# A change to a kernel

A Trainium2 kernel in Tile for eight cores. Each change is traced through the code before it is run; then its result is given, and at the end why.

## The inputs

From the reference program:

~~~python
kernel_name = 'mk_xattn_ffn_d1_seqx_r4_beda4d'
~~~

The reference program's inputs, by name, type and shape, before any split over the cores:

~~~text
x: bfloat16 [4, 512, 512]
ctx_1024: bfloat16 [4, 512, 256]
fside_BxSx2_0: bfloat16 [4, 512, 2]
L0_xattn_Wq: bfloat16 [512, 512]
L0_xattn_Wkv: bfloat16 [256, 1024]
L0_xattn_Wout: bfloat16 [512, 512]
L0_xattn_bout: bfloat16 [512]
L0_ffn_w1: bfloat16 [2048, 512]
L0_ffn_w2: bfloat16 [512, 2048]
L0_ffn_gamma: bfloat16 [512]
~~~

## The kernel

This version passes the check below.

~~~python
from contextlib import ExitStack
import ml_dtypes
import numpy as np
import concourse.bass as bass
import concourse.tile as tile
from concourse import mybir
from concourse.libnrt import PhysicalAddress, get_dma_mask_from_physical
F32 = mybir.dt.float32
F16 = mybir.dt.float16
BF = mybir.dt.bfloat16
ALU = mybir.AluOpType
ACT = mybir.ActivationFunctionType
AX = mybir.AxisListType
ENG = mybir.EngineType
MAGIC = 12582912.0
LIMIT = 240.0 * 240.0
GROUPS = [list(range(8))]
def input_shard_spec():
    b = ("core_a", "core_b")
    e = ("core_a", "core_b", "hbm")
    return {
        "x": (b, "hbm", None),
        "ctx_1024": (b, None, None),
        "fside_BxSx2_0": (b, None, None),
        "L0_ffn_w1": (e, None),
        "L0_ffn_w2": (None, e),
    }
def _consts():
    row = np.arange(128)
    bf = ml_dtypes.bfloat16
    f32c = np.zeros((128, 32), np.float32)
    f32c[:, 0:8] = np.tile(10000.0 ** (-np.arange(4) / 4.0) / (2 * np.pi), 2)[None, :]
    f32c[:, 8:12] = (row // 16 % 4)[:, None] == np.arange(4)[None, :]
    f32c[:, 12:20] = (row // 16)[:, None] == np.arange(8)[None, :]
    f32c[:, 20] = 1e-11
    sel = np.zeros((16, 2, 128), np.float32)
    d = row % 16
    sel[8 + d // 2, 0, row] = 1.0
    sel[d // 2, 1, row] = np.where(d % 2 == 0, -1.0, 1.0)
    return np.eye(128).astype(bf), f32c, sel.reshape(16, 256).astype(bf)
def kernel(tc, ins, outs):
    nc = tc.nc
    x, ctx, pos = ins["x"], ins["ctx_1024"], ins["fside_BxSx2_0"]
    Wq, Wkv, Wout = ins["L0_xattn_Wq"], ins["L0_xattn_Wkv"], ins["L0_xattn_Wout"]
    bout, w1, w2, gamma = ins["L0_xattn_bout"], ins["L0_ffn_w1"], ins["L0_ffn_w2"], ins["L0_ffn_gamma"]
    out = outs[0]
    identc, f32c, selc = _consts()
    seld = nc.inline_tensor(selc, name="selc")
    identd = nc.inline_tensor(identc, name="identc")
    f32d = nc.inline_tensor(f32c, name="f32c")
    V, P, S, T = nc.vector, nc.gpsimd, nc.scalar, nc.tensor
    with (
        tc.tile_pool(name="sb", bufs=1) as sb,
        tc.tile_pool(name="wk", bufs=2) as wk,
        tc.psum_pool(name="psq", bufs=2) as psq,
        tc.psum_pool(name="psu", bufs=1) as psu,
        tc.psum_pool(name="psm", bufs=1) as psm,
        ExitStack() as order_,
    ):
        every = {ENG.Activation, ENG.Pool, ENG.SP, ENG.DVE, ENG.PE}
        order_.enter_context(tc.manual_schedule(engines=every))
        def sbt(shape, dt, name):
            return sb.tile(shape, dt, name=name)
        once = {}
        def sb1(shape, dt, name):
            if name not in once:
                once[name] = sbt(shape, dt, name)
            return once[name]
        M = psm.tile([128, 512], F32, name="M")
        MK = [psm.tile([128, 512], F32, name=f"MK{i}") for i in range(2)]
        Ub = psu.tile([128, 512], F32, name="Ub")
        def mh(i, dt, n):
            return M[:, 256 * i : 256 * i + 256].bitcast(dt)[:, 0:n]
        ident = sbt([128, 128], BF, "ident")
        ident16 = sbt([128, 128], F16, "ident16")
        cst = sbt([128, 32], F32, "cst")
        sel = sbt([16, 256], BF, "sel")
        pos6 = sbt([128, 6, 2], BF, "pos6")
        xt = sbt([128, 2, 512], BF, "xt")
        ct = sbt([128, 4, 256], BF, "ct")
        wq = [sbt([128, 4, 256], BF, f"wq{i}") for i in range(2)]
        wk_ = [sbt([128, 2, 256], BF, f"wk_{i}") for i in range(2)]
        wv = sbt([128, 2, 512], BF, "wv")
        wo = sbt([128, 4, 512], BF, "wo")
        w1s = sbt([128, 2, 512], BF, "w1s")
        w2s = sbt([128, 4, 256], BF, "w2s")
        gam = sbt([128, 512], BF, "gam")
        bob = sbt([128, 512], BF, "bob")
        xb = sbt([128, 2, 512], BF, "xb")
        wkvv = Wkv.rearrange("(c p) f -> p c f", p=128)
        wqv = Wq.rearrange("(c p) f -> p c f", p=128)
        pid = S.partition_id()
        S.dma_start(out=pos6[:, 4:6, :], in_=pos[0, bass.ds((pid % 2) * 256, 256), :].rearrange("(p t) c -> p t c", t=2))
        D = nc.sync.dma_start
        D(out=xt[:], in_=x[0].rearrange("(p t) f -> p t f", t=2))
        D(out=cst[:], in_=f32d[:, :])
        D(out=pos6[:, 0:4, :], in_=pos[0].rearrange("(p t) c -> p t c", t=4))
        D(out=ct[:], in_=ctx[0].rearrange("(p t) f -> p t f", t=4))
        D(out=ident[:], in_=identd[:, :])
        D(out=sel[:], in_=seld[:, :])
        D(out=wk_[0][:], in_=wkvv[:, :, 0:256])
        D(out=wq[0][:], in_=wqv[:, :, 0:256])
        D(out=wv[:], in_=wkvv[:, :, 512:1024])
        D(out=wk_[1][:], in_=wkvv[:, :, 256:512])
        D(out=wq[1][:], in_=wqv[:, :, 256:512])
        D(out=w1s[:], in_=w1.rearrange("(c p) f -> p c f", p=128))
        D(out=w2s[:], in_=w2.rearrange("(c p) f -> p c f", p=128))
        D(out=wo[:], in_=Wout.rearrange("(c p) f -> p c f", p=128))
        D(out=bob[:], in_=bout[:].partition_broadcast(128))
        D(out=gam[:], in_=gamma[:].partition_broadcast(128))
        one = sbt([128, 1], F32, "one")
        blk = sbt([128, 8], BF, "blk")
        junk = sbt([128, 512], BF, "junk")
        vaug = sbt([128, 4, 32, 18], BF, "vaug")
        onesf = sbt([128, 128], F32, "onesf")
        maskb = sbt([128, 8, 128], BF, "maskb")
        warm = sbt([128, 512], BF, "warm")
        V.memset(warm[:], 0.0)
        V.memset(one[:], 0.0)
        V.memset(vaug[:, :, :, 16], 1.0)
        V.memset(onesf[:], 1.0)
        S.activation(junk[:, 0:1], one[:], ACT.Sin)
        for _ in range(8):
            T.matmul(Ub[:], lhsT=warm[:, 0:128], rhs=warm[:], start=True, stop=True)
        st = sbt([128, 2, 6], F32, "st")
        mv = sbt([128, 2, 2], F32, "mv")
        I32 = mybir.dt.int32
        def rsqrt_steps(y, hv, var, eps):
            tmp = sb1([128, 2], F32, "rsqrt")[:, 0 : y.free_size()]
            yield V.tensor_scalar(hv, var, eps, 0.5, ALU.add, ALU.mult)
            yield V.tensor_scalar(y.bitcast(I32), hv.bitcast(I32), -0.5, float(0x5F3759DF - 2**22), ALU.mult, ALU.add)
            for _ in range(2):
                yield V.tensor_tensor(tmp, y, y, ALU.mult)
                yield V.tensor_tensor(tmp, tmp, hv, ALU.mult)
                yield V.scalar_tensor_tensor(y, tmp, 1.5, y, ALU.subtract, ALU.mult)
        def rsqrt(*a):
            for _ in rsqrt_steps(*a):
                pass
        hv = sbt([128, 2], F32, "hv")
        ys = sbt([128, 2], F32, "ys")
        xc = sbt([128, 2, 512], BF, "xc")
        for t in range(2):
            V.bn_stats(st[:, t, :], xt[:, t, :])
        for t in range(2):
            V.bn_aggr(mv[:, t, :], st[:, t, :])
        turns = sbt([128, 6, 2, 8], F32, "turns")
        rnd = sbt([128, 96], F32, "rnd")
        tab = sbt([128, 6, 16], BF, "tab")
        V.tensor_tensor(turns[:, :, 0, :].rearrange("p t (c j) -> p t c j", c=2), pos6[:].unsqueeze(3).to_broadcast([128, 6, 2, 4]),
                        cst[:, 0:8].rearrange("p (c j) -> p c j", c=2).unsqueeze(1).to_broadcast([128, 6, 2, 4]), ALU.mult)
        V.tensor_scalar(turns[:, :, 1, :], turns[:, :, 0, :], 0.25, None, ALU.add)
        tf = turns[:].rearrange("p t s d -> p (t s d)")
        V.tensor_scalar(rnd[:], tf, MAGIC, MAGIC, ALU.add, ALU.subtract)
        V.tensor_tensor(rnd[:], tf, rnd[:], ALU.subtract)
        rstd = rsqrt_steps(ys[:], hv[:], mv[:, :, 1], 1e-5)
        wks = [sbt([128, 2, 128], BF, "wks0")]
        wqs = [sbt([128, 4, 128], BF, "wqs0")]
        def swap(dst, src, g0, g1):
            a, b = 128 * (g0 % 2), 128 * (g0 % 2) + 128 * (g1 - g0)
            for i in range(2):
                P.tensor_copy(dst[g0 // 2][:, :, a + i : b : 2], src[g0 // 2][:, :, a + 1 - i : b : 2])
        kTa = sbt([128, 4, 512], BF, "kTa")
        qTa = sbt([128, 4, 256], BF, "qTa")
        qma = sbt([128, 32, 256], BF, "qma")
        kT = [kTa[:, g, :] for g in range(4)]
        qT = [qTa[:, g, :] for g in range(4)]
        qm = [qma[:, 8 * g : 8 * g + 8, :] for g in range(4)]
        def mul(nm, g, p, tb, s, n):
            hold[nm, g, s] = wk.tile([128, n], BF, name=f"m{nm}{s}")
            V.tensor_tensor(hold[nm, g, s][:], p, tb[:, s, :], ALU.mult)
        def kp(g, s):
            w = (wk_, wks)[s][g // 2]
            for c in range(2):
                T.matmul(MK[s][:], lhsT=w[:, c, 128 * (g % 2) : 128 * (g % 2) + 128], rhs=cT[:, c, :], start=c == 0, stop=c == 1)
        def km(g, s):
            mul("k", g, MK[s][:], tabk, s, 512)
        def ka(g):
            V.tensor_tensor(kT[g], hold["k", g, 0][:], hold["k", g, 1][:], ALU.add)
        def qp(g, s):
            w = (wq, wqs)[s][g // 2]
            for c in range(4):
                T.matmul(M[:, 256 * s : 256 * s + 256], lhsT=w[:, c, 128 * (g % 2) : 128 * (g % 2) + 128], rhs=xT[:, c, :], start=c == 0, stop=c == 3)
        def qm_(g, s):
            mul("q", g, M[:, 256 * s : 256 * s + 256], tabq, s, 256)
        def qa(g):
            V.tensor_tensor(qT[g], hold["q", g, 0][:], hold["q", g, 1][:], ALU.add)
        def mask(g, t, h0=0, h1=8, E=V):
            E.tensor_tensor(qm[g][:, h0:h1, 128 * t : 128 * t + 128],
                            qT[g][:, 128 * t : 128 * t + 128].unsqueeze(1).to_broadcast([128, h1 - h0, 128]), maskb[:, h0:h1, :], ALU.mult)
        hold, vps = {}, {}
        pairs = [i ^ 1 for i in range(32)]
        def kpc(g, c):
            T.matmul(MK[0][:], lhsT=wk_[g // 2][:, c, 128 * (g % 2) : 128 * (g % 2) + 128], rhs=cT[:, c, :], start=c == 0, stop=c == 1)
        def qpc(g, c0, c1):
            for c in range(c0, c1):
                T.matmul(M[:, 0:256], lhsT=wq[g // 2][:, c, 128 * (g % 2) : 128 * (g % 2) + 128], rhs=xT[:, c, :], start=c == 0, stop=c == 3)
        def kmul(g, s):
            mul("k", g, MK[0][:], tabk, s, 512)
        def qmul(g, s):
            mul("q", g, M[:, 0:256], tabq, s, 256)
        def shuf(nm, g, n):
            hold[nm, g, 2] = wk.tile([128, n], BF, name=f"m{nm}2")
            V.stream_shuffle(hold[nm, g, 2][:].bitcast(I32), hold[nm, g, 1][:].bitcast(I32), pairs)
        def sub(nm, g, dst):
            V.tensor_tensor(dst[g], hold[nm, g, 0][:], hold[nm, g, 2][:], ALU.subtract)
        def vp(t, a):
            for c in range(2):
                T.matmul(a, lhsT=cT[:, c, 128 * t : 128 * t + 128], rhs=wv[:, c, :], start=c == 0, stop=c == 1)
            vps[t] = a
        def vev(t, E):
            E(vaug[:, t, :, 0:16], vps[t].rearrange("p (h d) -> p h d", d=16))
        Lt, Pt, U = {}, {}, {}
        order = [(0, 0), (1, 0), (0, 1), (1, 1), (0, 2), (0, 3), (1, 2), (1, 3)]
        steps = [(t, g, kt) for t, g in order for kt in range(4)]
        def qk(s):
            t, g, kt = steps[s]
            L = psq.tile([128, 2, 512], F32, name="L")
            for i in range(2):
                T.matmul(L[:, i, :], lhsT=kT[g][:, 128 * kt : 128 * kt + 128],
                         rhs=qm[g][:, 4 * i : 4 * i + 4, 128 * t : 128 * t + 128], start=True, stop=True)
            Lt[s] = L
        def ex(s):
            p = wk.tile([128, 8, 128], BF, name="Pt", bufs=3)
            S.activation(p[:].rearrange("p h q -> p (h q)"), Lt[s][:].rearrange("p a b -> p (a b)"), ACT.Exp, scale=0.25)
            Pt[s] = p
        def av(s):
            t, g, kt = steps[s]
            if kt == 0:
                U[t, g] = (MK[1], Ub)[s // 4 % 2][:, 0:136].rearrange("p (h d) -> p h d", d=17)
            for h in range(8):
                T.matmul(U[t, g][:, h, :], lhsT=Pt[s][:, h, :], rhs=vaug[:, kt, 8 * g + h, 0:17],
                         start=(kt == 0 and h == 0), stop=kt == 3, skip_group_check=True)
        an = sbt([128, 2, 512], BF, "an")
        aT = sbt([128, 4, 256], BF, "aT")
        def norm(t, g):
            u = U[t, g]
            rc = wk.tile([128, 8], F32, name="rc")
            V.reciprocal(rc[:], u[:, :, 16])
            V.tensor_tensor(an[:, t, 128 * g : 128 * g + 128].rearrange("p (h d) -> p h d", d=16), u[:, :, 0:16],
                            rc[:].unsqueeze(2).to_broadcast([128, 8, 16]), ALU.mult)
        def atr(t, g0, g1):
            if (t, g0) == (1, 3):
                pt = Ub[:, 272:336].bitcast(BF).rearrange("p (g q) -> p g q", g=1)
            else:
                pt = mh(1, BF, 128 * (g1 - g0)).rearrange("p (g q) -> p g q", q=128)
            for g in range(g0, g1):
                T.transpose(pt[:, g - g0, :], an[:, t, 128 * g : 128 * g + 128], ident[:])
            hold["a"] = pt
        def aev(t, g0, g1):
            V.tensor_copy(aT[:, g0:g1, 128 * t : 128 * t + 128], hold["a"])
        sqk = sbt([128, 4, 512], BF, "sqk")
        sqq = sbt([128, 4, 256], BF, "sqq")
        flag = sbt([1, 1], mybir.dt.int32, "flag")
        def sq(g):
            P.tensor_tensor(sqk[:, g, :], kT[g], kT[g], ALU.mult)
            P.tensor_tensor(sqq[:, g, :], qT[g], qT[g], ALU.mult)
        mx = sbt([128, 2], BF, "mx")
        mx2 = sbt([1, 2], F32, "mx2")
        def bound(i):
            if type(i) is tuple:
                for g in i:
                    for t in range(6):
                        src = sqk[:, g, 128 * t : 128 * t + 128] if t < 4 else sqq[:, g, 128 * (t - 4) : 128 * (t - 3)]
                        o = 32 * t + 8 * g
                        T.matmul(M[:, o : o + 8], lhsT=src, rhs=blk[:], start=True, stop=True)
            elif i == 1:
                V.tensor_reduce(mx[:, 0:1], M[:, 0:128], AX.X, ALU.max)
                V.tensor_reduce(mx[:, 1:2], M[:, 128:192], AX.X, ALU.max)
            elif i == 2:
                pt = mh(0, BF, 256)
                for j in range(2):
                    T.transpose(pt[0:1, 128 * j : 128 * j + 128], mx[:, j : j + 1], ident[:])
            else:
                V.tensor_reduce(mx2[:], mh(0, BF, 256)[0:1, :].rearrange("p (j q) -> p j q", j=2), AX.X, ALU.max)
                V.tensor_scalar(flag[:], mx2[:, 0:1], mx2[:, 1:2], LIMIT, ALU.mult, ALU.is_le)
        def with_max():
            fq = wk.tile([128, 256], BF, name="fq")
            fk = wk.tile([128, 512], BF, name="fk")
            fv = wk.tile([128, 4, 16], BF, name="fv")
            with tc.For_i(0, 32, 1) as h:
                V.tensor_copy(fq[:], qma[:, bass.ds(h, 1), :].rearrange("p o q -> p (o q)"))
                V.tensor_copy(fk[:], kTa[:, bass.ds(h // 8, 1), :].rearrange("p o k -> p (o k)"))
                V.tensor_copy(fv[:], vaug[:, :, bass.ds(h, 1), 0:16].rearrange("p k o d -> p k (o d)"))
                for t in range(2):
                    l = MK[0]
                    T.matmul(l[:], lhsT=fq[:, 128 * t : 128 * t + 128], rhs=fk[:], start=True, stop=True)
                    nm = wk.tile([128, 1], F32, name="fnm")
                    sm = wk.tile([128, 1], F32, name="fsm")
                    rs = wk.tile([128, 1], F32, name="frs")
                    V.tensor_reduce(nm[:], l[:], AX.X, ALU.max)
                    V.tensor_scalar(nm[:], nm[:], -0.25, None, ALU.mult)
                    p = wk.tile([128, 512], BF, name="fp")
                    pT = wk.tile([128, 512], BF, name="fpT")
                    S.activation(p[:], l[:], ACT.Exp, bias=nm[:], scale=0.25, accum_out=sm[:])
                    pt = MK[1][:].bitcast(BF)[:, 0:512]
                    for k in range(4):
                        T.transpose(pt[:, 128 * k : 128 * k + 128], p[:, 128 * k : 128 * k + 128], ident[:])
                    V.tensor_copy(pT[:], pt)
                    u = M[:, 0:16]
                    for k in range(4):
                        T.matmul(u, lhsT=pT[:, 128 * k : 128 * k + 128], rhs=fv[:, k, :], start=k == 0, stop=k == 3)
                    V.reciprocal(rs[:], sm[:])
                    V.tensor_scalar(an[:, t, bass.ds(h * 16, 16)], u, rs[:], None, ALU.mult)
        W = {}
        ab = sbt([128, 2], F32, "ab")
        def wsum(i):
            w = (w1s if i == 0 else w2s)[:].rearrange("p a b -> p (a b)")
            V.tensor_reduce(ab[:, i : i + 1], w, AX.X, ALU.add, apply_absolute_value=True)
        def wgather():
            aball = sbt([128, 8, 2], F32, "aball")
            with tc.collective(replica_groups=GROUPS, shared_outs=[aball[:]], sems=1) as cc:
                (recv,) = cc.sems
                inc = cc.remote_dma_broadcast_einops(aball[:], ab[:], remote_sem=recv, repeat="R p f -> S p R f")
                cc.wait_inc(recv, inc, acquire=[aball[:]])
            W["aball"] = aball
        mean = sbt([128, 2], F32, "mean")
        mean127 = sbt([128, 2], F32, "mean127")
        sc = sbt([128, 2], F32, "sc")
        lim = sbt([128, 2, 2], F32, "lim")
        part = sbt([128, 2], F32, "part")
        def wpart():
            V.tensor_reduce(part[:], W["aball"][:].rearrange("p r f -> p f r"), AX.X, ALU.add)
        def wtot():
            T.matmul(M[:, 0:2], lhsT=onesf[:], rhs=part[:], start=True, stop=True)
        def wscale():
            V.tensor_scalar(mean[:], M[:, 0:2], 1.0 / (2048 * 512), 1e-5, ALU.mult, ALU.max)
            V.reciprocal(sc[:], mean[:])
            for j, f in enumerate((1.25, -1.25)):
                V.tensor_scalar(lim[:, j, :], mean[:], f, None, ALU.mult)
            V.tensor_scalar(mean127[:], mean[:], 1.0 / 127.0, None, ALU.mult)
        def wclip(i):
            w = (w1s if i == 0 else w2s)[:].rearrange("p a b -> p (a b)")
            W["c", i] = wk.tile([128, 1024], BF, name="wc")
            V.tensor_scalar(W["c", i][:], w, lim[:, 0, i : i + 1], lim[:, 1, i : i + 1], ALU.min, ALU.max)
        def wround(i):
            W["r", i] = wk.tile([128, 1024], F16, name="wr")
            V.tensor_scalar(W["r", i][:], W["c", i][:], sc[:, i : i + 1], 1536.0, ALU.mult, ALU.add)
            W["t", i] = sbt([128, 1024], BF, f"wt{i}")
        def wtr(i, h):
            pt = M[:, 0:256].bitcast(F16)
            r = W["r", i]
            for j in range(4):
                if i == 0:
                    c, o = 2 * h + j // 2, j % 2
                    src = r[:, 512 * o + 128 * c : 512 * o + 128 * c + 128]
                else:
                    src = r[:, 256 * j + 128 * h : 256 * j + 128 * h + 128]
                T.transpose(pt[:, 128 * j : 128 * j + 128], src, ident16[:])
        def wev(i, h):
            pt = M[:, 0:256].bitcast(F16)
            V.tensor_scalar(W["t", i][:, 512 * h : 512 * h + 512], pt, 1536.0, None, ALU.subtract)
        def wsend(i):
            ev = sbt([128, 8, 1024], BF, f"wt{i}all")
            with tc.collective(replica_groups=GROUPS, shared_outs=[ev[:]], sems=1) as cc:
                (recv,) = cc.sems
                inc = cc.remote_dma_broadcast_einops(ev[:], W["t", i][:], remote_sem=recv, repeat="R p f -> S p R f")
                cc.wait_inc(recv, inc, acquire=[ev[:]])
            W["all", i] = ev
        y2 = [sbt([128, 512], BF, f"y2{t}") for t in range(2)]
        F = {}
        def wouta(t):
            a = MK[t][:]
            T.matmul(a[:], lhsT=ident[:], rhs=xb[:, t, :], start=True, stop=False)
            F["y1p", t] = a
        def woutb(t, g):
            T.matmul(F["y1p", t][:], lhsT=aT[:, g, 128 * t : 128 * t + 128], rhs=wo[:, g, :], start=False, stop=g == 3 or (t, g) == (1, 2), skip_group_check=(t, g) == (1, 3))
        def ln2a(t):
            a = F["y1p", t]
            F["y1", t] = sb1([128, 512], F32, f"y1_{t}")
            s6 = sb1([128, 6], F32, f"s6{t}")
            m2 = sb1([128, 2], F32, f"m2v{t}")
            lv = sb1([128, 1], F32, f"lv{t}")
            sinv = sb1([128, 1], F32, f"sinv{t}")
            V.bn_stats(s6[:], a[:])
            V.bn_aggr(m2[:], s6[:])
            F["ln", t] = m2, lv, sinv
        def ln2s(t):
            m2, lv, sinv = F["ln", t]
            S.activation(lv[:], m2[:, 1:2], ACT.Ln, bias=cst[:, 20:21], scale=1.0 + 1e-6)
            S.activation(sinv[:], lv[:], ACT.Exp, scale=-0.5)
        def ln2g(t):
            a, m2 = F["y1p", t], F["ln", t][0]
            gz = sb1([128, 512], F32, f"gz{t}")
            am = sb1([128, 1], F32, f"am{t}")
            V.scalar_tensor_tensor(gz[:], a[:], m2[:, 0:1], gam[:], ALU.subtract, ALU.mult)
            V.tensor_reduce(am[:], gz[:], AX.X, ALU.max, apply_absolute_value=True)
            F["gz", t] = gz, am
        def ln2r(t):
            (gz, am), sinv = F["gz", t], F["ln", t][2]
            A = sb1([128, 1], F32, f"A{t}")
            rA = sb1([128, 1], F32, f"rA{t}")
            dq = sb1([128, 1], F32, f"dq{t}")
            V.tensor_scalar(A[:], am[:], sinv[:], 1e-5, ALU.mult, ALU.max)
            V.reciprocal(rA[:], A[:])
            V.scalar_tensor_tensor(rA[:], rA[:], 127.0, sinv[:], ALU.mult, ALU.mult)
            F["A", t] = A, rA, dq
        def ln2q(t):
            gz, (A, rA, dq) = F["gz", t][0], F["A", t]
            zq = sb1([128, 512], F16, f"zq{t}")
            V.tensor_scalar(zq[:], gz[:], rA[:], 1536.0, ALU.mult, ALU.add)
            V.tensor_scalar(dq[:], A[:], mean127[:, 0:1], None, ALU.mult)
            F["zq", t], F["dq", t] = zq, dq
        def y1keep(t):
            S.copy(F["y1", t][:], F["y1p", t])
        def ztr(t):
            F["zp", t] = mh(1, F16, 512).rearrange("p (c q) -> p c q", c=4)
            for c in range(4):
                T.transpose(F["zp", t][:, c, :], F["zq", t][:, 128 * c : 128 * c + 128], ident16[:])
        def zev(t):
            zT = sb1([128, 4, 128], BF, f"zT{t}")
            V.tensor_scalar(zT[:], F["zp", t], 1536.0, None, ALU.subtract)
            F["zT", t] = zT
            F["hh", t] = sb1([128, 2048], BF, f"hh{t}")
            F["hm", t] = sb1([128, 4], F32, f"hm{t}")
            F["hq", t] = sb1([128, 2048], F16, f"hq{t}")
            F["hT", t] = sb1([128, 16, 128], BF, f"hT{t}")
        def ffn1(t, b, c0=0, c1=4):
            w1v = W["all", 0][:].rearrange("p r (c o) -> p r c o", c=4)
            if b % 2 == 0 and ("hp", t, b // 2) not in F:
                F["hp", t, b // 2] = psq.tile([128, 2, 512], F32, name="hp", tag="L")
            for c in range(c0, c1):
                T.matmul(F["hp", t, b // 2][:, b % 2, :], lhsT=F["zT", t][:, c, :], rhs=w1v[:, 2 * b : 2 * b + 2, c, :], start=c == 0, stop=c == 3)
        def hpiece(t, b):
            return F["hh", t][:, 512 * b : 512 * b + 512]
        def gelu(t, b):
            S.activation(hpiece(t, b), F["hp", t, b // 2][:, b % 2, :], ACT.Gelu, scale=F["dq", t][:])
        def hred(t, i):
            V.tensor_reduce(F["hm", t][:, i : i + 1], hpiece(t, i), AX.X, ALU.max, apply_absolute_value=True)
        def hscale(t):
            hm = F["hm", t]
            A2 = sbt([128, 1], F32, f"A2{t}")
            rA2 = sbt([128, 1], F32, f"rA2{t}")
            dq2 = sbt([128, 1], F32, f"dq2{t}")
            V.tensor_reduce(A2[:], hm[:], AX.X, ALU.max)
            V.tensor_scalar(A2[:], A2[:], 1.0 / 127.0, 1e-5 / 127.0, ALU.mult, ALU.max)
            V.reciprocal(rA2[:], A2[:])
            for b in range(4):
                V.tensor_scalar(F["hq", t][:, 512 * b : 512 * b + 512], hpiece(t, b), rA2[:], 1536.0, ALU.mult, ALU.add)
            V.tensor_scalar(dq2[:], A2[:], mean[:, 1:2], None, ALU.mult)
            F["dq2", t] = dq2
        def htr(t, j):
            pt = F["pth", t, j] = MK[j][:].bitcast(F16).rearrange("p (c q) -> p c q", q=128)
            for c in range(8):
                o = 128 * (8 * j + c)
                T.transpose(pt[:, c, :], F["hq", t][:, o : o + 128], ident16[:])
        def hev(t, j, c0=0, c1=8):
            src, dst = F["pth", t, j][:, c0:c1, :], F["hT", t][:, 8 * j + c0 : 8 * j + c1, :]
            if j == 0:
                S.activation(dst, src, ACT.Copy, bias=-1536.0)
            else:
                V.tensor_scalar(dst, src, 1536.0, None, ALU.subtract)
        def ffn2(acc, t, c0, c1, lo=0, hi=512):
            w2v = W["all", 1][:].rearrange("p r (c o) -> p r c o", c=2)
            for i in range(c0, c1):
                c = (i + 8) % 16
                T.matmul(acc, lhsT=F["hT", t][:, c, :], rhs=w2v[:, c // 2, c % 2, lo:hi], start=i == 0, stop=i == 15)
        def yout(acc, t, lo=0, hi=512):
            V.scalar_tensor_tensor(y2[t][:, lo:hi], acc, F["dq2", t][:], F["y1", t][:, lo:hi], ALU.mult, ALU.add)
        pieces = [(0, 0, 256), (0, 256, 512), (1, 0, 256), (1, 256, 512)]
        gall = [sbt([128, 8, hi - lo], BF, f"gall{i}") for i, (t, lo, hi) in enumerate(pieces)]
        def to_rank0(arm):
            base = arm.logical - arm.logical % 8
            pas = [p for p in map(PhysicalAddress.from_phys, range(arm.pa.phys // 8 * 8, arm.pa.phys // 8 * 8 + 8))]
            rank = {p.to_logical() - base: p for p in pas}
            return arm.logical % 8, rank, lambda r: get_dma_mask_from_physical(rank[r].phys, rank[0].phys)
        ov = out[:].flatten_outer_dims().rearrange("(r p t) f -> p r t f", r=8, t=2)
        def send(cc, i):
            t, lo, hi = pieces[i]
            whole, slot, src = gall[i][:], lambda r: gall[i][:, r, :], y2[t][:, lo:hi]
            for arm in tc.SwitchCoreId([ENG.Pool], n=128):
                me, rank, mask = to_rank0(arm)
                if me == 0:
                    cc.wait_entry_barrier(synchronizes=[whole])
                    cc.wait_inc(cc.sems[i], sum(mask(r).bit_count() for r in range(1, 8)), acquire=[whole])
                else:
                    cc.remote_dma(slot(me), src, remote_sem=cc.sems[i], pid=rank[0].pnc, routing_id=rank[0].rid, dma_engine_mask=mask(me))
        vc = V.tensor_copy
        P.tensor_copy(maskb[:], cst[:, 12:20].unsqueeze(2).to_broadcast([128, 8, 128]))
        swap(wks, wk_, 0, 1)
        swap(wqs, wq, 0, 1)
        P.tensor_copy(blk[:], cst[:, 12:20])
        P.tensor_copy(ident16[:], ident[:])
        for t in range(2):
            P.tensor_tensor(xb[:, t, :], xt[:, t, :], bob[:], ALU.add)
        cT = sbt([128, 2, 512], BF, "cT")
        xT = sbt([128, 4, 256], BF, "xT")
        tabT = sbt([16, 6, 128], BF, "tabT")
        tabk = sbt([128, 2, 512], BF, "tabk")
        tabq = sbt([128, 2, 256], BF, "tabq")
        tabr = sbt([128, 2, 16], BF, "tabr")
        ptk = psq.tile([128, 2, 512], F32, name="ptab", tag="L")
        pc = psq.tile([128, 2, 512], F32, name="ptc", tag="L")
        px = Ub[:].bitcast(BF).rearrange("p (t c q) -> p t c q", t=2, c=4)
        pcb = pc[:].bitcast(BF)
        ptt = M[:].bitcast(BF)[0:16, 0:768].rearrange("p (t k) -> p t k", t=6)
        ptq = pc[:, :, 256:512]
        S.activation(tab[:].rearrange("p t d -> p (t d)"), rnd[:], ACT.Sin, scale=2 * np.pi)
        for c in range(2):
            for t in range(4):
                T.transpose(pcb[:, c, 128 * t : 128 * t + 128], ct[:, t, 128 * c : 128 * c + 128], ident[:])
        for t in range(4):
            T.transpose(ptt[:, t, :], tab[:, t, :], ident[:])
        S.copy(tabT[:, 0:4, :], ptt[:, 0:4, :])
        for c in range(2):
            vc(cT[:, c, :], pcb[:, c, 0:512])
            next(rstd)
        for t in range(2):
            V.tensor_scalar(xc[:, t, :], xt[:, t, :], mv[:, t, 0:1], None, ALU.subtract)
            next(rstd)
        kp(0, 0)
        for s in range(2):
            T.matmul(ptk[:, s, :], lhsT=sel[:, 128 * s : 128 * s + 128], rhs=tabT[:, 0:4, :], start=True, stop=True)
        for s in range(2):
            S.copy(tabk[:, s, :], ptk[:, s, :])
        for t in range(2):
            for c in range(4):
                T.transpose(px[:, t, c, :], xc[:, t, 128 * c : 128 * c + 128], ident[:])
        for _ in rstd:
            pass
        for t in range(2):
            V.tensor_scalar(tabr[:, t, :], tab[:, 4 + t, :], ys[:, t : t + 1], None, ALU.mult)
        kp(0, 1)
        for t in range(2):
            T.transpose(ptt[:, 4 + t, :], tabr[:, t, :], ident[:])
        vc(xT[:, :, 0:128], px[:, 0])
        vc(xT[:, :, 128:256], px[:, 1])
        S.copy(tabT[:, 4:6, :], ptt[:, 4:6, :])
        va = psq.tile([128, 2, 512], F32, name="va", tag="L")
        vp(0, va[:, 0, :])
        km(0, 0)
        km(0, 1)
        for s in range(2):
            T.matmul(ptq[:, s, :], lhsT=sel[:, 128 * s : 128 * s + 128], rhs=tabT[:, 4:6, :], start=True, stop=True)
        qp(0, 0)
        qp(0, 1)
        vp(1, va[:, 1, :])
        S.copy(tabq[:], ptq)
        S.preload_act_table_set("natural_log_exp_and_others")
        ka(0)
        for s in range(2):
            qm_(0, s)
        qa(0)
        mask(0, 0, 0, 4)
        mask(0, 0, 4, 8)
        for t in range(2):
            vp(2 + t, MK[t][:])
            vev(t, S.copy)
        qk(0)
        qk(1)
        for t in range(2, 4):
            vev(t, S.copy)
        qpc(1, 0, 4)
        mask(0, 1)
        def chain(g, k, q, m0, m1):
            return [*((k + c, L(kpc, g, c)) for c in range(2)), (k + 2, L(kmul, g, 0)), (k + 2, L(kmul, g, 1)), (k + 3, L(shuf, "k", g, 512)), (k + 3, L(sub, "k", g, kT)),
                    (q, L(qpc, g, 0, 2)), (q + 1, L(qpc, g, 2, 4)), (q + 2, L(qmul, g, 0)), (q + 2, L(qmul, g, 1)), (q + 3, L(shuf, "q", g, 256)), (q + 3, L(sub, "q", g, qT)),
                    (m0, L(mask, g, 0)), (m1, L(mask, g, 1, 0, 8, P)), (m1 + 1, L(sq, g))]
        L = lambda f, *a: (lambda: f(*a))
        work = [
            (0, L(kpc, 1, 0)), (0, L(qmul, 1, 0)), (0, L(qmul, 1, 1)), (0, L(shuf, "q", 1, 256)), (0, L(sub, "q", 1, qT)),
            (1, L(kpc, 1, 1)), (1, L(kmul, 1, 0)), (1, L(kmul, 1, 1)), (2, L(shuf, "k", 1, 512)), (2, L(sub, "k", 1, kT)),
            (3, L(mask, 1, 0)),
            *chain(2, 4, 6, 10, 12),
            (3, L(wsum, 0)), (5, L(norm, *order[0])), (5, L(wsum, 1)), (5, wgather), (4, L(mask, 1, 1, 0, 8, P)),
            (9, L(norm, *order[1])), (10, L(sq, 0)),
            (13, L(norm, *order[2])), (17, L(norm, *order[3])),
            *chain(3, 8, 10, 13, 16), (13, L(sq, 1)),
            (14, wpart), (15, wtot), (15, wscale), (15, L(wclip, 0)), (15, L(wround, 0)), (16, L(wclip, 1)), (16, L(wround, 1)),
            (13, L(wouta, 0)), (14, L(atr, 0, 0, 2)), (14, L(aev, 0, 0, 2)), (16, L(woutb, 0, 0)), (17, L(woutb, 0, 1)),
            (18, L(wtr, 0, 0)), (18, L(wev, 0, 0)), (19, L(wtr, 0, 1)), (19, L(wev, 0, 1)), (19, L(wsend, 0)),
            (20, L(wtr, 1, 0)), (20, L(wev, 1, 0)), (21, L(wtr, 1, 1)), (21, L(wev, 1, 1)), (21, L(wsend, 1)),
            (18, L(atr, 1, 0, 2)), (18, L(aev, 1, 0, 2)),
            (20, L(norm, *order[4])), (21, L(atr, 0, 2, 3)), (21, L(aev, 0, 2, 3)),
            (22, L(bound, (0, 1))), (23, L(bound, (2, 3))), (23, L(bound, 1)), (24, L(norm, *order[5])), (24, L(woutb, 0, 2)),
            (25, L(atr, 0, 3, 4)), (25, L(aev, 0, 3, 4)), (25, L(bound, 2)), (25, L(bound, 3)), (26, L(woutb, 0, 3)), (26, L(ln2a, 0)), (27, L(ln2g, 0)),
            (28, L(norm, *order[6])), (29, L(ln2r, 0)), (29, L(ln2q, 0)), (29, L(wouta, 1)), (29, L(woutb, 1, 0)),
            (29, L(atr, 1, 2, 3)), (29, L(aev, 1, 2, 3)), (30, L(woutb, 1, 1)), (30, L(ztr, 0)), (30, L(zev, 0)), (31, L(woutb, 1, 2)),
        ]
        for s in range(32):
            if s == 29:
                ln2s(0)
            ex(s)
            if s + 2 < 32:
                qk(s + 2)
            av(s)
            for at, f in work:
                if at == s:
                    f()
        for g_ in gall:
            P.memset(g_[:], 0.0)
        norm(1, 3)
        y1keep(0)
        ffn1(0, 0)
        safe = nc.values_load(flag[:], min_val=0, max_val=1)
        with tc.If(safe == 0, preferred_fallthrough_block=False):
            with_max()
            for t in range(2):
                atr(t, 0, 3 + (t == 0))
                aev(t, 0, 3 + (t == 0))
                wouta(t)
                for g in range(3 + (t == 0)):
                    woutb(t, g)
            ln2a(0)
            ln2s(0)
            ln2g(0)
            ln2r(0)
            ln2q(0)
            y1keep(0)
            ztr(0)
            zev(0)
            ffn1(0, 0)
        with tc.collective(replica_groups=GROUPS, shared_outs=[g_[:] for g_ in gall], sems=4) as cc:
            atr(1, 3, 4)
            aev(1, 3, 4)
            ffn1(0, 1, 0, 2)
            woutb(1, 3)
            ffn1(0, 1, 2, 4)
            ln2a(1)
            ln2s(1)
            S.activation(junk[:, 0:1], one[:], ACT.Gelu)
            for b in range(2, 4):
                ffn1(0, b)
            ln2g(1)
            y1keep(1)
            for b in range(4):
                gelu(0, b)
            ln2r(1)
            ln2q(1)
            ztr(1)
            zev(1)
            for b in range(4):
                hred(0, b)
            hscale(0)
            for j in range(2):
                for b in range(2 * j, 2 * j + 2):
                    ffn1(1, b)
                for b in range(2 * j, 2 * j + 2):
                    gelu(1, b)
            for b in range(3):
                hred(1, b)
            for j in (1, 0):
                htr(0, j)
            hev(0, 1, 0, 4)
            hev(0, 1, 4, 8)
            hev(0, 0, 0, 4)
            hev(0, 0, 4, 8)
            hred(1, 3)
            hscale(1)
            ffn2(Ub[:], 0, 0, 16)
            yout(Ub[:], 0)
            send(cc, 0)
            send(cc, 1)
            for j in (1, 0):
                htr(1, j)
            hev(1, 1, 0, 4)
            hev(1, 1, 4, 8)
            hev(1, 0, 0, 4)
            hev(1, 0, 4, 8)
            acc = [M[:, 0:256], psq.tile([128, 256], F32, name="acc", tag="L")[:]]
            for h in range(2):
                ffn2(acc[h], 1, 0, 16, 256 * h, 256 * h + 256)
                yout(acc[h], 1, 256 * h, 256 * h + 256)
                send(cc, 2 + h)
        for i, (t, lo, hi) in enumerate(pieces):
            if lo == 0 and t == 0:
                D(out=ov[:, 0, 0], in_=y2[0][:])
            elif t == 1:
                D(out=ov[:, 0, 1, lo:hi], in_=y2[1][:, lo:hi])
            D(out=ov[:, 1:8, t, lo:hi], in_=gall[i][:, 1:8])
~~~

## The check

Each version is built for the chip and then run in the instruction-level simulator with its race detector on. The run must end, and the outputs must be finite and agree with the reference within bounds. A version can fail by a data race, a semaphore race, a deadlock, NaN or inf, wrong values, a read of memory that it has not written, or a refusal by the build. The simulator fills memory that was never written with NaN and refuses most reads of bytes that still belong to an earlier tile. Tile gives a tile its slot at its first write; tiles of one tag take their slots in the order in which the code first writes them, while other ready work may be reordered; a deadlock over slots is found when the kernel is built.

## Change 1, to the kernel above

~~~diff
--- before.py
+++ after.py
@@ -303,9 +303,17 @@
                     V.tensor_scalar(an[:, t, bass.ds(h * 16, 16)], u, rs[:], None, ALU.mult)
         W = {}
         ab = sbt([128, 2], F32, "ab")
+        I16 = mybir.dt.int16
+        wab = sbt([128, 2, 1024], BF, "wab")
+        ones2 = sbt([128, 1], BF, "ones2")
+        def wabs(i):
+            w = (w1s if i == 0 else w2s)[:].rearrange("p a b -> p (a b)")
+            V.tensor_scalar(wab[:, i, :].bitcast(I16), w.bitcast(I16), 0x7FFF, None, ALU.bitwise_and)
         def wsum(i):
-            w = (w1s if i == 0 else w2s)[:].rearrange("p a b -> p (a b)")
-            V.tensor_reduce(ab[:, i : i + 1], w, AX.X, ALU.add, apply_absolute_value=True)
+            for j in range(8):
+                T.matmul(M[:, 480 + i : 481 + i], lhsT=wab[:, i, 128 * j : 128 * j + 128], rhs=ones2[:], start=j == 0, stop=j == 7)
+        def wkeep():
+            V.tensor_copy(ab[:], M[:, 480:482])
         def wgather():
             aball = sbt([128, 8, 2], F32, "aball")
             with tc.collective(replica_groups=GROUPS, shared_outs=[aball[:]], sems=1) as cc:
@@ -480,6 +488,7 @@
         swap(wqs, wq, 0, 1)
         P.tensor_copy(blk[:], cst[:, 12:20])
         P.tensor_copy(ident16[:], ident[:])
+        P.memset(ones2[:], 1.0)
         for t in range(2):
             P.tensor_tensor(xb[:, t, :], xt[:, t, :], bob[:], ALU.add)
         cT = sbt([128, 2, 512], BF, "cT")
@@ -551,30 +560,32 @@
             vev(t, S.copy)
         qpc(1, 0, 4)
         mask(0, 1)
-        def chain(g, k, q, m0, m1):
-            return [*((k + c, L(kpc, g, c)) for c in range(2)), (k + 2, L(kmul, g, 0)), (k + 2, L(kmul, g, 1)), (k + 3, L(shuf, "k", g, 512)), (k + 3, L(sub, "k", g, kT)),
-                    (q, L(qpc, g, 0, 2)), (q + 1, L(qpc, g, 2, 4)), (q + 2, L(qmul, g, 0)), (q + 2, L(qmul, g, 1)), (q + 3, L(shuf, "q", g, 256)), (q + 3, L(sub, "q", g, qT)),
-                    (m0, L(mask, g, 0)), (m1, L(mask, g, 1, 0, 8, P)), (m1 + 1, L(sq, g))]
         L = lambda f, *a: (lambda: f(*a))
+        def rope(nm, g):
+            f, n, dst = (kmul, 512, kT) if nm == "k" else (qmul, 256, qT)
+            f(g, 1)
+            f(g, 0)
+            shuf(nm, g, n)
+            sub(nm, g, dst)
+        N = lambda i: L(norm, *order[i])
         work = [
-            (0, L(kpc, 1, 0)), (0, L(qmul, 1, 0)), (0, L(qmul, 1, 1)), (0, L(shuf, "q", 1, 256)), (0, L(sub, "q", 1, qT)),
-            (1, L(kpc, 1, 1)), (1, L(kmul, 1, 0)), (1, L(kmul, 1, 1)), (2, L(shuf, "k", 1, 512)), (2, L(sub, "k", 1, kT)),
-            (3, L(mask, 1, 0)),
-            *chain(2, 4, 6, 10, 12),
-            (3, L(wsum, 0)), (5, L(norm, *order[0])), (5, L(wsum, 1)), (5, wgather), (4, L(mask, 1, 1, 0, 8, P)),
-            (9, L(norm, *order[1])), (10, L(sq, 0)),
-            (13, L(norm, *order[2])), (17, L(norm, *order[3])),
-            *chain(3, 8, 10, 13, 16), (13, L(sq, 1)),
-            (14, wpart), (15, wtot), (15, wscale), (15, L(wclip, 0)), (15, L(wround, 0)), (16, L(wclip, 1)), (16, L(wround, 1)),
-            (13, L(wouta, 0)), (14, L(atr, 0, 0, 2)), (14, L(aev, 0, 0, 2)), (16, L(woutb, 0, 0)), (17, L(woutb, 0, 1)),
-            (18, L(wtr, 0, 0)), (18, L(wev, 0, 0)), (19, L(wtr, 0, 1)), (19, L(wev, 0, 1)), (19, L(wsend, 0)),
-            (20, L(wtr, 1, 0)), (20, L(wev, 1, 0)), (21, L(wtr, 1, 1)), (21, L(wev, 1, 1)), (21, L(wsend, 1)),
-            (18, L(atr, 1, 0, 2)), (18, L(aev, 1, 0, 2)),
-            (20, L(norm, *order[4])), (21, L(atr, 0, 2, 3)), (21, L(aev, 0, 2, 3)),
-            (22, L(bound, (0, 1))), (23, L(bound, (2, 3))), (23, L(bound, 1)), (24, L(norm, *order[5])), (24, L(woutb, 0, 2)),
-            (25, L(atr, 0, 3, 4)), (25, L(aev, 0, 3, 4)), (25, L(bound, 2)), (25, L(bound, 3)), (26, L(woutb, 0, 3)), (26, L(ln2a, 0)), (27, L(ln2g, 0)),
-            (28, L(norm, *order[6])), (29, L(ln2r, 0)), (29, L(ln2q, 0)), (29, L(wouta, 1)), (29, L(woutb, 1, 0)),
-            (29, L(atr, 1, 2, 3)), (29, L(aev, 1, 2, 3)), (30, L(woutb, 1, 1)), (30, L(ztr, 0)), (30, L(zev, 0)), (31, L(woutb, 1, 2)),
+            (0, L(kpc, 1, 0)), (0, L(rope, "q", 1)),
+            (1, L(kpc, 1, 1)), (1, L(rope, "k", 1)), (1, L(wabs, 0)), (1, L(wabs, 1)),
+            (3, L(wsum, 0)), (3, L(mask, 1, 0)), (3, L(mask, 1, 1, 0, 8, P)), (3, N(0)),
+            (4, L(kpc, 2, 0)), (4, L(wsum, 1)), (4, wkeep), (4, wgather),
+            (5, L(kpc, 2, 1)), (5, L(rope, "k", 2)),
+            (6, L(qpc, 2, 0, 2)), (7, L(qpc, 2, 2, 4)), (7, N(1)), (7, L(rope, "q", 2)),
+            (8, L(kpc, 3, 0)), (9, L(kpc, 3, 1)), (8, L(mask, 2, 0)), (8, L(mask, 2, 1, 0, 8, P)), (8, L(sq, 0)), (9, L(rope, "k", 3)),
+            (10, L(qpc, 3, 0, 2)), (11, L(qpc, 3, 2, 4)), (11, N(2)), (11, L(rope, "q", 3)),
+            (12, L(mask, 3, 0)), (12, L(mask, 3, 1, 0, 8, P)), *((12, L(sq, g)) for g in range(1, 4)), (12, L(wouta, 0)),
+            (13, wpart), (14, wtot), (14, wscale), (14, L(wclip, 0)), (14, L(wclip, 1)), (15, L(wround, 0)), (15, L(wround, 1)),
+            (15, L(atr, 0, 0, 2)), (15, L(aev, 0, 0, 2)), (15, N(3)), (16, L(woutb, 0, 0)),
+            (17, L(wtr, 0, 0)), (17, L(wev, 0, 0)), (18, L(wtr, 0, 1)), (18, L(wev, 0, 1)), (18, L(wsend, 0)), (18, L(atr, 1, 0, 2)), (18, L(aev, 1, 0, 2)),
+            (19, L(wtr, 1, 0)), (19, L(wev, 1, 0)), (19, N(4)), (20, L(wtr, 1, 1)), (20, L(wev, 1, 1)), (20, L(wsend, 1)),
+            (20, L(atr, 0, 2, 3)), (20, L(aev, 0, 2, 3)), (21, L(woutb, 0, 1)), (22, L(woutb, 0, 2)), (23, N(5)),
+            (24, L(atr, 0, 3, 4)), (24, L(aev, 0, 3, 4)), (24, L(bound, (0, 1))), (25, L(woutb, 0, 3)), (25, L(ln2a, 0)), (26, L(ln2g, 0)),
+            (26, L(bound, (2, 3))), (27, L(bound, 1)), (27, N(6)), (28, L(bound, 2)), (28, L(wouta, 1)), (28, L(ln2r, 0)), (28, L(ln2q, 0)), (28, L(bound, 3)),
+            (29, L(woutb, 1, 0)), (29, L(atr, 1, 2, 3)), (29, L(aev, 1, 2, 3)), (29, L(ztr, 0)), (29, L(zev, 0)), (30, L(woutb, 1, 1)), (31, L(woutb, 1, 2)),
         ]
         for s in range(32):
             if s == 29:
~~~

### Trace

1. Hunks in order.
   - Hunk 1 adds `wab` [128, 2, 1024] BF, `ones2` [128, 1] BF and `wabs`. `wsum` becomes eight matmuls into `M[:, 480 + i]`, and `wkeep` copies `M[:, 480:482]` to `ab`.
   - Hunk 2 adds `P.memset(ones2[:], 1.0)`.
   - Hunk 3 replaces `chain` by `rope`, adds `N` and moves most entries of `work` to a new step. It touches banks `M`, `MK[0]`, `MK[1]`, `Ub`, tags `mk*`, `mq*`, `wc`, `wr`, and the tiles of `ln2*`. Its last context lines are `for s in range(32):` and `if s == 29:`, both unaltered.

2. Space. Growth is 4096 + 32 bytes per partition. The sum for `sb`, with 32-byte rounding:
   - loads and constants 25760, next group 9280, statistics and tables 3200, `wks`/`wqs` 1536, `kTa`/`qTa`/`qma` 22528;
   - `an` to `mx2` 10336, small weight tiles 256, `wt*` and `wt*all` 36864, `y2` 2048, LN and FFN tiles 37632;
   - `gall` 16384, `cT` to `tabr` 8768. Total 174592.
   - `wk` holds 6144 + 3072 + 6144 + 64 + 7616 + 8192 = 31232, giving 205824 before the change and 209952 after. About 208 KiB (212992) is usable by the Trainium skill's page "SBUF — State Buffer", so about 3040 bytes remain. It fits.

3. Operands of `wabs`: int16 views of SBUF tiles and a bitwise AND with 0x7FFF, which clears the bf16 sign. Bitwise mode passes raw bits, and 0x7FFF has no sign extension trouble in the low 16 bits. `w1s` and `w2s` come from DMAs traced earlier. `wabs` at step 1 writes `wab` before `wsum(0)` at step 3 and `wsum(1)` at step 4. `ones2` is written by Pool before the loop. All bytes have writers.

4. Arithmetic of `wsum`: for each j, `lhsT` is [128, 128] and `rhs` [128, 1], so the output partition m receives the sum over p of `wab[p, i, 128j+m]`. j = 0 starts, j = 3 adds, j = 7 stops. `wpart` and `wtot` later sum over ranks and partitions, so the total equals that of the removed reduction. The inputs are non-negative bf16 and the accumulation is fp32.

5. Does the start of `wsum(1)` destroy column 480? A starting matmul clears the bits of the bank, not its data (the Trainium skill, "PSUM — Partial Sum Buffer"). Column 480 has already stopped, so its sum survives until `wkeep` at step 4. Is another group open in `M` then? `qpc(1, 0, 4)` ended before the loop, and `qpc(2, 0, 2)` begins at step 6. None is open.

6. Split groups. `qpc(2)` runs at 6 and 7, `qpc(3)` at 10 and 11; nothing in steps 6 to 7 or 10 to 11 writes `M` between the halves. `kpc(2)` at 4 and 5, `kpc(3)` at 8 and 9 own `MK[0]`, and `av` uses `MK[1]` and `Ub`. Each `rope` follows its second half in the list. `wouta(0)` opens `MK[0]` at 12, after `rope("k", 3)` at 9.

7. Inputs of `qk`. `qk(8)` is issued at s = 6 and needs `mask(1, 0)` (3). `qk(12)` at s = 10 needs `mask(1, 1)` (3). `qk(16)` at s = 14 needs `mask(2, 0)` (8, after `rope("q", 2)` at 7). `qk(20)` at s = 18 needs `mask(3, 0)` (12). `qk(24)` and `qk(28)` need masks of 8 and 12. All precede.

8. Norms. `N(i)` stands at 4i + 3, and `av(s)` is emitted before the work of s, so `av(4i+3)` is complete in the code's order. `U` block 0 is `MK[1]`, block 1 `Ub`, block 6 `MK[1]`, block 7 `Ub`. `wouta(1)` takes `MK[1]` at 28, after `N(6)` at 27.

9. Transposes of `an`. `atr(0, 0, 2)` at 15 needs norms 0 and 2 (3, 11). `atr(1, 0, 2)` at 18 needs norms 1 and 3 (7, 15). `atr(0, 2, 3)` at 20 follows `N(4)` at 19, `atr(0, 3, 4)` at 24 follows `N(5)` at 23, and `atr(1, 2, 3)` at 29 follows `N(6)`. Each `aev` directly follows its `atr`, so `hold["a"]` is right.

10. Weights. `wkeep`, `wgather` (4), `wpart` (13), `wtot`, `wscale`, clips (14), rounds (15), `wtr` (17 to 20) keep their producer order. `wc` and `wr` each see two tiles for two slots. `bound` groups at 24 and 26 write columns 0 to 191 of `M`; `atr(0, 3, 4)` at 24 writes from column 256 and precedes them. `bound(1)` at 27 reads, then `bound(2)` and `bound(3)` at 28.

11. The LN chain of tile 0. New entries: `(25, L(ln2a, 0))`, `(26, L(ln2g, 0))`, `(28, L(ln2r, 0)), (28, L(ln2q, 0))`. `ln2a` creates the handle `sinv` through `sb1` but does not write it; its writes are `s6` and `m2`. The only writer of `sinv` is `S.activation(sinv[:], lv[:], ACT.Exp, scale=-0.5)` in `ln2s`. Where is `ln2s(0)` called before the loop reaches 28? Only under `if s == 29:`, at the head of step 29. The other call, inside `tc.If`, comes after the loop.

12. Hand trip. At s = 25 the handle exists. At s = 26 `gz` and `am` are written. At s = 28 the work list runs `V.tensor_scalar(A[:], am[:], sinv[:], 1e-5, ALU.mult, ALU.max)`, and then `V.scalar_tensor_tensor(rA[:], rA[:], 127.0, sinv[:], ...)`. At s = 29 `ln2s(0)` writes `sinv` for the first time. The two reads precede the only write.
    Could a dependency move them later? The dependency recorded for a read is on an earlier write, and none exists; the later write is ordered behind the read. Every engine is also in `manual_schedule`. In the older list `ln2r` stood at 29, where `ln2s(0)` at the head of the same trip came first.

13. Consequence. `sinv` is named `sinv0` in `sb` with one buffer, and Tile gives it a slot at its first write, which has not occurred at that read. The access is to memory never written. Were it let through, NaN would enter `rA` and `zq`. The unwritten read comes first.

14. Remaining places. `ztr(0)` at 29 uses columns 256 to 511 of `M` after `aev(1, 2, 3)`. `woutb(1, 0)` to `(1, 2)` at 29 to 31 find `aT` written (18, 29). `sq(1)` to `sq(3)` at 12 follow the ropes. No other fault appears.

15. Weighing. The new matmul sums, masks, norms and bank uses close. One fault is certain on every schedule: `ln2r(0)` moved to step 28 while `ln2s(0)` stays at 29, so `sinv` is read before any write. The forecast is a failure as an unwritten read; a builder's refusal of the slotless tile is a lesser alternative.

Verdict before the run: it reads memory that it has not written, or goes out of bounds (chance of passing: 3 in 100).

### Result

The version read memory that it had not written, or went out of bounds.

~~~text
concourse.bass_interp.WorkerFailure: Worker process crashed during simulation: 1 (exit code 1), 2 (exit code 1), 3 (exit code 1), 4 (exit code 1), 5 (exit code 1), 6 (exit code 1), 7 (exit code 1), 8 (exit code 1)
Worker 1 raised RuntimeError: Attempt to read data for sbuf tensor sinv0_859 (id: 139) accessed memory that's uninitialized
(The other workers' errors are in this exception's `raised`, and on stderr.)
~~~

## Trying a fix

Step 12 of the trace found this fault: the message's `sinv0_859` is the tile `sinv0`, read by `ln2r(0)` at trip 28 and first written by `ln2s(0)` at trip 29. Moving `ln2s(0)` to the head of trip 28 keeps the change's list intact.

~~~diff
--- before.py
+++ after.py
@@ -589,5 +589,5 @@
         ]
         for s in range(32):
-            if s == 29:
+            if s == 28:
                 ln2s(0)
             ex(s)
~~~

`ln2a(0)` writes `m2` at trip 25, so `ln2s(0)` at the head of 28 has its input and fills `lv0` and `sinv0` before `ln2r(0)`. `ln2s(1)` already precedes `ln2r(1)`. No bytes or banks are added. The two activations only move ahead of `ex(28)`. What remains is a value or race fault in the new sums or bank order that the first fault hid; a recount of `M`, `MK[0]` and `MK[1]` shows none. Chance of passing: 89 in 100.

The patched version passed the check.

The pass confirms that `ln2s(0)` at trip 28 supplies `sinv` before `ln2r(0)` reads it, and shows no second fault in the simulator; the patched version was not run on a chip. The patch cures the fault and gives up no part of the change: the two activations stand ahead of `ex(28)` instead of `ex(29)`. Moving `ln2r(0)` and `ln2q(0)` back to 29 is another place to mend, at the cost of that part of the change.

## Why change 1 failed

In unrolled code such as this, a dependency that Tile itself records can make a read wait only for a write traced before it. The message names the tile; that its read comes first is read from the code's order. In the passing kernel `ln2r(0)` stood at 29, behind the call at the head of the same trip.

A chip would be harmed too: `ln2r` would scale by whatever those bytes held, and the `zq` and `dq` that `ln2q` makes from it feed the FFN whenever the `safe == 0` arm, which recomputes it, is not taken (not run).

The trace in hindsight. The forecast was right. Steps 11 and 12 decided it, and they hold.

The result settles that the build accepts the read and that the simulator stops at it. The patched version, with one line changed, settles that the tiles of step 2 fit, and it bears out the bank order of steps 5 to 10 as far as the simulator checks it.

To carry over. When entries of a work list are moved to earlier steps, check each moved reader against producers issued outside the list, such as a call fixed by `if s == 29:`, which do not move with it.
